# A change to a kernel

A Trainium2 kernel in raw Bass. Each change is traced through the code before it is run; then its result is given, and at the end why.

## The inputs

The reference program's inputs, by name, type and shape:

~~~text
x: float32 [2, 2048, 512]
ctx_1024: float32 [2, 154, 512]
mask_Bx1xSxS2_ik1: int32 [2, 1, 2048, 154]
L0_attn_w_qkv: float32 [1536, 512]
L0_attn_b_qkv: float32 [1536]
L0_attn_w_o: float32 [512, 512]
L0_attn_b_o: float32 [512]
L0_xattn_W_q: float32 [512, 512]
L0_xattn_b_q: float32 [512]
L0_xattn_W_k: float32 [512, 512]
L0_xattn_b_k: float32 [512]
L0_xattn_W_v: float32 [512, 512]
L0_xattn_b_v: float32 [512]
L0_xattn_W_o: float32 [512, 512]
L0_xattn_b_o: float32 [512]
L0_ffn_W_r: float32 [512, 512]
L0_ffn_W_k: float32 [512, 512]
L0_ffn_W_v: float32 [512, 512]
L0_ffn_mu_r: float32 [512]
L0_ffn_mu_k: float32 [512]
~~~

## The kernel

This version passes the check below. Parts that the changes do not touch are left out, as marked.

~~~python
import numpy as np
import concourse.bass as bass
from concourse import mybir
from concourse.alu_op_type import AluOpType as ALU
F32 = mybir.dt.float32
F32R = mybir.dt.float32r
I32 = mybir.dt.int32
ACT = mybir.ActivationFunctionType
P = 128
B, S, D = 2, 2048, 512
KT = D // P
CTX = 154
HEADS, DK = 16, D // 16
HPG = P // DK
# ... lines 15 to 17 left out
GT = 256
TPG = GT // P
NG = B * S // GT
# ... lines 21 to 24 left out
EPS = 1e-5
# ... lines 26 to 34 left out
        self.up = (self.sem, step)
    def at(self, n, k=None):
        return self.sem, (n * self.per + (self.per if k is None else k)) * self.step
class Map:
    def __init__(self, nc):
        self.nc, self.at, self.end = nc, -(-nc.sbuf_base // 32) * 32, nc.sbuf_usable_end
# ... lines 41 to 60 left out
def three_pass(pe, out, sta, mov, first=True, last=True):
    pe.matmul(out, sta[0], mov[0], start=first, stop=False, skip_group_check=True)
    pe.matmul(out, sta[0], mov[1], start=False, stop=False, skip_group_check=True)
    return pe.matmul(out, sta[1], mov[0], start=False, stop=last, skip_group_check=True)
# ... lines 65 to 70 left out
def prologue(nc, io, mem, banks, weights, kv, m_in, xt, x_ring, place, fold_in):
# ... lines 72 to 93 left out
    for b in range(B):
        row = b * CTX
        while row < b * CTX + P:
            n, to = min(b * CTX + P - row, P - row % P), row - b * CTX
            placements.append((v_first[to:to + n, b, :], v_raw[row % P:row % P + n, row // P, :]))
            row += n
    for j in range(HPG):
        for b in range(B):
            row = b * CTX + P
            while row < (b + 1) * CTX:
                n, to = min((b + 1) * CTX - row, P - row % P), j * DK + row - b * CTX - P
# ... lines 105 to 108 left out
    with ExitStack() as ctx:
        flag = lambda name, per=1, step=1: Flag(nc, ctx, name, per, step)
# ... lines 111 to 127 left out
        def sp_program(sp):
            def load(j):
                if j >= RING:
                    sp.wait_ge(*split_lo.at(j - RING))
                    sp.wait_ge(*summed.at(j - RING))
                sp.dma_start(x_in[j % RING][:], io["x_rows"][j * P:(j + 1) * P, :]).then_inc(*x_here[j % RING].up)
            for j in range(RING):
                load(j)
            sp.dma_start(ctx_t[:], wide("ctx_cols")).then_inc(*ctx_in.up)
            sp.dma_start(w_v[:], wide("cross_wv")).then_inc(*wv_in.up)
            sp.dma_start(w_k[:], wide("cross_wk")).then_inc(*wk_in.up)
            sp.dma_start(bv_row[:], io["rows"][3:4, :].broadcast_to([P, D])).then_inc(*bv_in.up)
            sp.dma_start(col_sb[:], io["cols"]).then_inc(*cols_in.up)
            for j in range(RING, 5 * RING):
                load(j)
            sp.wait_ge(*v_sum.at(0))
            sp.wait_ge(*zeroed.at(0))
            for dst, src in placements:
                sp.dma_start(dst, src).then_inc(*placed.up)
            for j in range(5 * RING, TILES):
                load(j)
            sp.wait_ge(*gram_mm.at(TILES - 1))
            sp.wait_ge(*split_lo.at(TILES - 1))
            sp.wait_ge(*summed.at(TILES - 1))
            sp.dma_start(xt_in[:], wide("x_cols")[:, :, 0:GT]).then_inc(*xt_here.up)
            sp.wait_ge(*placed.at(0))
        def act_program(act):
# ... lines 155 to 160 left out
            def weight_high(i):
                raw, hi, _ = weights[early[i]]
                act.wait_ge(*w_here[early[i]].at(0))
                act.activation(hi[:], raw[:], ACT.Copy).then_inc(*w_high.up)
            def take_sums(b):
                act.wait_ge(*gram_mm.at((b + 1) * HALF - 1))
                for i in range(1, KT, 2):
                    c0 = min(i * P, D - 2 * P)
                    act.activation(g[b][:, i, c0:D], gram[b][i][:, c0:D], ACT.Copy).then_inc(*g_act.up)
# ... lines 170 to 174 left out
            for r, name in enumerate(("self_bk", "self_bv", "self_bo")):
                act.dma_start(f[name][:], io["rows"][r:r + 1, :].broadcast_to([P, D])).then_inc(*fold_in.up)
# ... lines 177 to 198 left out
        def dve_program(dve):
            def low(*tiles):
                for j in tiles:
# ... lines 202 to 205 left out
                    dve.tensor_tensor(x_lo[i][:], x_in[i][:], f32(x_hi[i][:]), ALU.subtract).then_inc(*split_lo.up)
            def weight_low(i):
                raw, hi, lo = weights[early[i]]
                dve.wait_ge(*w_high.at(i))
                dve.tensor_tensor(lo[:], raw[:], f32(hi[:]), ALU.subtract).then_inc(*w_low.up)
            def take_sums(b):
                dve.wait_ge(*gram_mm.at((b + 1) * HALF - 1))
                for i in range(0, KT, 2):
                    c0 = min(i * P, D - 2 * P)
                    dve.tensor_copy(g[b][:, i, c0:D], gram[b][i][:, c0:D]).then_inc(*g_dve.up)
# ... lines 216 to 222 left out
            def take_t(*parts):
                for i in parts:
                    dve.wait_ge(*t_mm.at(0, i + 1))
                    dve.scalar_tensor_tensor(t[0][:, i, :], f["self_bv"][:], f["s_col"][:, 0, i:i + 1], t_bank[i][:],
                                             ALU.mult, ALU.add).then_inc(*t_ok.up)
            low(0, 1, 2, 3, 4, 5, 6, 7)
            dve.wait_ge(*bv_in.at(0))
            for r, (r0, rn) in enumerate(rows_of):
                dve.wait_ge(*v_mm.at(0, r + 1))
                dve.tensor_tensor(v_raw[0:rn, r, :], gram[1][r][0:rn, :], bv_row[0:rn, :],
                                  ALU.add).then_inc(*v_sum.up)
# ... lines 234 to 246 left out
            dve.tensor_scalar(s_part[:], f["self_bv"][:], float(S) / P, None, ALU.mult).then_inc(*s_part_ok.up)
            for k in range(KT):
                dve.wait_ge(*s_part_ok.at(0, k + 1))
                dve.scalar_tensor_tensor(s_part[:], f["self_wv"][:, k, :], f["s_col"][:, 0, k:k + 1], s_part[:],
                                         ALU.mult, ALU.add).then_inc(*s_part_ok.up)
# ... lines 252 to 259 left out
            for q in range(KT):
                dve.wait_ge(*u_ok.at(0, q + 1))
                if q == 0:
                    dve.tensor_scalar(c_part[:], u0[:, q, :], col_sb[:, q:q + 1], None, ALU.mult).then_inc(*c_part_ok.up)
                else:
                    dve.wait_ge(*c_part_ok.at(0, q))
                    dve.scalar_tensor_tensor(c_part[:], u0[:, q, :], col_sb[:, q:q + 1], c_part[:],
                                             ALU.mult, ALU.add).then_inc(*c_part_ok.up)
            take_sums(1)
            dve.wait_ge(*xt_high.at(0))
            dve.tensor_tensor(xt_lo[:], xt_in[:], f32(xt_hi[:]), ALU.subtract).then_inc(*xt_low.up)
            for i in range(KT):
                dve.wait_ge(*m_out.at(0, i + 1))
                dve.tensor_tensor(t[0][:, i, i * P:(i + 1) * P], t[0][:, i, i * P:(i + 1) * P], ident[:],
                                  ALU.add).then_inc(*m_eye.up)
                dve.wait_ge(*m_high.at(0, i + 1))
                dve.tensor_tensor(m_lo[:, i, :], t[0][:, i, :], f32(m_hi[:, i, :]), ALU.subtract).then_inc(*m_low.up)
            take_mirror(1)
            dve.wait_ge(*c_mm.at(0))
            dve.tensor_tensor(c_row[:], c_bank[:], f["self_bo"][:], ALU.add).then_inc(*c_ok.up)
        def pool_program(pool):
# ... lines 281 to 285 left out
            def add(j):
# ... lines 287 to 290 left out
                pool.tensor_tensor(x_sum[:, b, :], x_sum[:, b, :], x_in[j % RING][:], ALU.add).then_inc(*summed.up)
# ... lines 292 to 304 left out
        def pe_program(pe):
            def sums(*tiles):
                for j in tiles:
# ... lines 308 to 311 left out
                    for r in range(KT):
                        c0 = min(r * P, D - 2 * P)
                        cols = slice(r * P, (r + 1) * P)
# ... lines 315 to 363 left out
            for q in range(KT):
                cols = slice(q * P, (q + 1) * P)
# ... lines 366 to 390 left out
def main_tiles(mem):
# ... lines 392 to 399 left out
    tile["prob_t"] = mem.place("prob_t", [P, HPG + 1, GT])
    tile["ot_hi"], tile["ot_lo"] = mem.pair("o_t", [P, HG, GT])
    for i in range(2):
        tile[f"x2_{i}"] = mem.place(f"x2_{i}", [P, TPG, D])
    tile["x2t"] = mem.place("x2_t", [P, KT, 1 + GT])
    tile["diff"] = mem.place("diff", [P, KT, GT])
    tile["gate"] = mem.place("gate_then_y", [P, TPG, D])
    for g in "kr":
        tile["mix_" + g] = mem.raw_pair("mix_" + g, [P, KT, GT])
    relu = mem.shared("relu", [P, KT, GT])
    ka_hi = mem.place("k_act_hi", [P, KT, GT], F32R)
    square = mem.shared("square", [P, KT, GT])
    tile["k_act"] = relu, square, ka_hi, mem.place("k_act_lo", [P, KT, GT], F32R)
    return tile
def layers(nc, io, mem, tile, psum, weights, kv, m_in, xt, park, fold, out):
# ... lines 415 to 428 left out
    d0, d1 = (x[:] for x in psum[3:5])
    LAST = NG - 1
    rest_t, value = rv_bank[:, 0:GT], rv_bank[:, GT:2 * GT]
    live = lambda n: 0 <= n < NG
    batch = lambda n: n // GPB
    halves = lambda bank: bank[:].rearrange("p (k n) -> p k n", k=2)
    by_k = lambda bank: bank[:].rearrange("p (k n) -> p k n", k=KT)
    with ExitStack() as ctx:
        x1, prob, rest, x2 = ([tile[f"{x}{i}"] for i in range(2)] for x in ("x1_", "prob", "rest", "x2_"))
        q, pt, ot_hi, ot_lo, x2t, diff = (tile[x] for x in ("q", "prob_t", "ot_hi", "ot_lo", "x2t", "diff"))
        mixed, mix = ({g: tile["mix_" + g][part] for g in "kr"} for part in (0, slice(1, 3)))
        relu, square, ka_hi, ka_lo = tile["k_act"]
        gate = y3 = tile["gate"]
        mask_in = mem.place("mask_in", [P, TPG, CTX], I32)
        mask_add = [mem.place(f"mask_add{i}", [P, TPG, CTX]) for i in range(2)]
        norm = {k: (mem.place(f"stats_{k}", [P, TPG, 6]), mem.place(f"moments_{k}", [P, TPG, 2]),
                    mem.place(f"var_{k}", [P, TPG]), mem.place(f"rstd_{k}", [P, TPG])) for k in (1, 2, 3)}
        neg_half = mem.place("neg_half", [P, TPG])
        minus_one = mem.place("minus_one", [P, HPG])
        row_min, row_sum, row_inv = (mem.place(x, [P, 2, TPG, HPG]) for x in ("row_min", "row_sum", "row_inv"))
        two = {"y": (d1, d0), "x1": (d1, d0), "q": (d0, d1), "o": (d1, d0), "x2": (d0, d1), "k": (d0, d1), "r": (d1, d0),
               "v": (d0, d1)}
        free = [s_bank[:, i, :] for i in range(HPG)]
        last = {("o", LAST): (d0, d1), ("x2", LAST - 1): (d1, d0), ("r", LAST - 2): (d0, d1), ("r", LAST - 1): free[0:2],
                ("r", LAST): free[0:2], ("x2", LAST): free[2:4], ("v", LAST): free[2:4]}
        bank = lambda kind, n, i: last.get((kind, n), two[kind])[i]
        m_bank = (d0, d1, d1, d0)
        flag = lambda name, per=1, step=1: Flag(nc, ctx, name, per, step)
        setup = flag("constants", 4)
        w_here, w_hi_ok, w_lo_ok, bo_here = flag("wv_here", 1, 16), flag("wv_hi"), flag("wv_lo"), flag("bo_here", 1, 16)
        ft_mm, ft_ok = flag("fold_t_mm", KT), flag("fold_t_ok", KT)
        fs_part, fc_part = flag("fold_s_part", 1 + KT), flag("fold_c_part", KT)
        c_parked, m_parked = flag("c_parked", 1, 16), flag("m_parked", 1, 16)
        fkv_mm, fkv_ok = flag("fold_kv_mm"), flag("fold_kv_ok", 2 * KT)
        fu_mm, fu_ok, fc_mm, fc_ok = flag("fold_u_mm", KT), flag("fold_u_ok", KT), flag("fold_c_mm"), flag("fold_c_ok")
        fm_mm, fm_out, fm_eye = (flag(x, KT) for x in ("fold_m_mm", "fold_m_out", "fold_m_eye"))
# ... lines 465 to 467 left out
        y_mm, y_sum = flag("y_mm", TPG), flag("y_sum", TPG)
        ln_stat, ln_mom, ln_ok = ({k: flag(f"{x}{k}", TPG) for k in (1, 2, 3)} for x in ("stat", "mom", "ln"))
        ln_var, ln_rstd = ({k: flag(f"{x}{k}") for k in (1, 2, 3)} for x in ("var", "rstd"))
        tr1_mm, x1t_hi_ok, x1t_lo_ok, x1_bo = flag("tr1_mm", TPG), flag("x1t_hi", TPG), flag("x1t_lo", TPG), flag("x1_bo")
        q_mm, q_out = flag("q_mm", 2), flag("q_out", 2)
        mask_here, mask_ok = flag("mask_here", 1, 16), flag("mask_ok")
        s_mm = flag("s_mm", HG)
        s_min, p_exp, p_inv, p_norm, t_mm, t_out = (
            flag(x, UNITS) for x in ("s_min", "p_exp", "p_inv", "p_norm", "t_mm", "t_out"))
        rest_mm, rest_out, pv_mm, ot_hi_ok, ot_lo_ok = (
            flag(x, HG) for x in ("rest_mm", "rest_out", "pv_mm", "ot_hi", "ot_lo"))
        o_mm, o_sum = flag("o_mm", TPG), flag("o_sum", TPG)
        tr2_mm, x2t_out, carried, diff_ok = flag("tr2_mm", TPG), flag("x2t_out", TPG), flag("carried"), flag("diff_ok")
        mix_ok, mix_hi, mix_lo = ({g: flag(x + g) for g in "kr"} for x in ("mixed_ok_", "mix_hi_", "mix_lo_"))
# ... lines 482 to 487 stand in the diff
                    sp.wait_ge(*mask_ok.at(n - 1))
                sp.dma_start(mask_in[:], io["mask"][n * GT:(n + 1) * GT, :]
                             .rearrange("(t p) c -> p t c", p=P)).then_inc(*mask_here.up)
            def load_x(n):
                sp.wait_ge(*q_mm.at(n - 1))
                sp.dma_start(x_in[:], x_cols[:, :, n * GT:(n + 1) * GT]).then_inc(*x_here.up)
            def load_batch(b):
                sp.wait_ge(*c_parked.at(0))
                sp.wait_ge(*m_parked.at(0))
                sp.wait_ge(*y_mm.at(b * GPB - 1))
                sp.dma_start(m_raw[:], m_park.rearrange("p (k n) -> p k n", k=KT)).then_inc(*m_here.up)
                sp.wait_ge(*y_sum.at(b * GPB - 1))
                sp.dma_start(c_row[:], c_park).then_inc(*c_here.up)
            def store(n):
                sp.wait_ge(*ln_ok[3].at(n))
                sp.dma_start(out[n * GT:(n + 1) * GT, :].rearrange("(t p) d -> p t d", p=P),
                             y3[:]).then_inc(*out_kept.up)
            load_mask(0)
            sp.dma_start(bo_row[:], io["rows"][4:5, :].broadcast_to([P, D])).then_inc(*bo_here.up)
            for n in range(-1, NG + 3):
                a, e = n + 1, n - 2
# ... lines 509 to 515 stand in the diff
                if live(a + 1):
                    load_mask(a + 1)
                    load_x(a + 1)
                if n == 1:
                    sp.wait_ge(*fm_eye.at(0))
                    sp.dma_start(m_park.rearrange("p (k n) -> p k n", k=KT), t1[:]).then_inc(*m_parked.up)
# ... lines 522 to 528 stand in the diff
                act.activation(w["ffn_wv"][0][:], raw["ffn_wv"][:], ACT.Copy).then_inc(*w_hi_ok.up)
            def take_u(*parts):
                for k in parts:
                    act.wait_ge(*fu_mm.at(0, k + 1))
                    act.activation(u1[:, k, :], (d1, d0)[k % 2][:], ACT.Copy).then_inc(*fu_ok.up)
            def take_m(i):
                act.wait_ge(*fm_mm.at(0, i + 1))
                act.activation(t1[:, i, :], m_bank[i], ACT.Copy).then_inc(*fm_out.up)
            def x_high(n):
                act.wait_ge(*x_here.at(n - 1))
                act.activation(xt_hi[:], x_in[:], ACT.Copy).then_inc(*x_hi_ok.up)
            def x1t_high(n, t):
                act.wait_ge(*tr1_mm.at(n, t + 1))
                act.activation(xt_hi[:, :, t * P:(t + 1) * P], by_k(bank("x1", n, t)), ACT.Copy).then_inc(*x1t_hi_ok.up)
            def take_q(n, h):
# ... lines 544 to 546 left out
                for i in range(2):
                    g = 2 * h + i
                    m = act.activation(q[:, g, :], bank("q", n, h)[:, i * GT:(i + 1) * GT], ACT.Identity, bias=bq[:, g:g + 1])
                m.then_inc(*q_out.up)
            def exponentials(n, g, t):
                buf = g % 2
                act.wait_ge(*s_min.at(n, g * TPG + t + 1))
                for h in range(HPG):
                    keys = prob[buf][:, t, h * CTX:(h + 1) * CTX]
                    m = act.activation(keys, keys, ACT.Exp, bias=row_min[:, buf, t, h:h + 1], scale=-1.0,
                                       accum_out=row_sum[:, buf, t, h:h + 1])
                m.then_inc(*p_exp.up)
            def take_turned(n, g, t):
                act.wait_ge(*t_mm.at(n, g * TPG + t + 1))
# ... lines 561 to 572 left out
            def k_relu_half(n, h):
                kt2 = slice(2 * h, 2 * h + 2)
# ... lines 575 to 577 left out
                elif h == 0:
                    act.wait_ge(*m_parked.at(0))
                act.activation(relu[:, kt2, :], halves(bank("k", n, h)), ACT.Relu).then_inc(*k_relu.up)
            def k_high(n, h):
                kt2 = slice(2 * h, 2 * h + 2)
                act.wait_ge(*k_sq.at(n, h + 1))
                act.activation(ka_hi[:, kt2, :], square[:, kt2, :], ACT.Copy).then_inc(*ka_hi_ok.up)
            def r_gate(n, t):
                act.wait_ge(*r_mm.at(n, t + 1))
                if n:
                    act.wait_ge(*out_kept.at(n - 1))
                act.activation(gate[:, t, :], bank("r", n, t)[:], ACT.Tanh, scale=0.5).then_inc(*r_out.up)
            def turned_x2(n, t):
                act.wait_ge(*tr2_mm.at(n, t + 1))
                act.wait_ge(*carried.at(n))
                act.activation(x2t[:, :, 1 + t * P:1 + (t + 1) * P], by_k(bank("x2", n, t)),
                               ACT.Copy).then_inc(*x2t_out.up)
# ... lines 595 to 691 left out
            r_gate(LAST - 2, 0)
# ... lines 693 to 697 left out
            r_gate(LAST - 2, 1)
# ... lines 699 to 701 left out
            o_high(LAST, 2)
            take_turned(LAST, 3, 0)
            mix_high(LAST - 1, "k")
            take_turned(LAST, 3, 1)
            take_rest(LAST, 3)
            k_relu_half(LAST - 1, 0)
            o_high(LAST, 3)
            k_high(LAST - 1, 0)
# ... lines 710 to 719 stand in the diff
                k_relu_half(LAST, h)
                k_high(LAST, h)
            for t in range(TPG):
                r_gate(LAST, t)
        def dve_program(dve):
            def weight_low():
                dve.wait_ge(*w_hi_ok.at(0))
                dve.tensor_tensor(w["ffn_wv"][1][:], raw["ffn_wv"][:], f32(w["ffn_wv"][0][:]),
                                  ALU.subtract).then_inc(*w_lo_ok.up)
            def take_t():
                for i in range(KT):
                    dve.wait_ge(*ft_mm.at(0, i + 1))
                    dve.scalar_tensor_tensor(t1[:, i, :], fold["self_bv"][:], s_col[:, 1, i:i + 1], s_bank[:, i, :],
                                             ALU.mult, ALU.add).then_inc(*ft_ok.up)
            def sum_weights():
                dve.tensor_scalar(s_part[:], fold["self_bv"][:], float(S) / P, None, ALU.mult).then_inc(*fs_part.up)
                for k in range(KT):
                    dve.wait_ge(*fs_part.at(0, k + 1))
                    dve.scalar_tensor_tensor(s_part[:], fold["self_wv"][:, k, :], s_col[:, 1, k:k + 1], s_part[:],
                                             ALU.mult, ALU.add).then_inc(*fs_part.up)
            def take_kv():
                dve.wait_ge(*fkv_mm.at(0))
                for k, r, c in head_blocks():
                    dve.tensor_copy(kv_t1[r, k, r], d0[r, c]).then_inc(*fkv_ok.up)
            def bias_u():
                for k in range(KT):
                    dve.wait_ge(*fu_ok.at(0, k + 1))
                    if k == 0:
                        dve.tensor_scalar(c_part[:], u1[:, k, :], col_sb[:, k:k + 1], None, ALU.mult).then_inc(*fc_part.up)
                    else:
                        dve.wait_ge(*fc_part.at(0, k))
                        dve.scalar_tensor_tensor(c_part[:], u1[:, k, :], col_sb[:, k:k + 1], c_part[:],
                                                 ALU.mult, ALU.add).then_inc(*fc_part.up)
            def take_c():
                dve.wait_ge(*fc_mm.at(0))
                dve.tensor_tensor(fold["c_row"][:], d1[:], fold["self_bo"][:], ALU.add).then_inc(*fc_ok.up)
            def add_one():
                for i in range(KT):
                    cols = slice(i * P, (i + 1) * P)
                    dve.wait_ge(*fm_out.at(0, i + 1))
                    dve.tensor_tensor(t1[:, i, cols], t1[:, i, cols], ident[:], ALU.add).then_inc(*fm_eye.up)
            def make_mask(n):
                dve.wait_ge(*mask_here.at(n))
                dve.tensor_scalar(mask_add[n % 2][:], mask_in[:], 0.0, NEG, ALU.is_equal, ALU.mult).then_inc(*mask_ok.up)
            def moments(key, n, t, rows):
                st, mo, var, _ = norm[key]
                dve.bn_stats(st[:, t, :], rows[:, t, :]).then_inc(*ln_stat[key].up)
                dve.wait_ge(*ln_stat[key].at(n, t + 1))
                dve.bn_aggr(mo[:, t, :], st[:, t, :]).then_inc(*ln_mom[key].up)
                if t == TPG - 1:
                    dve.wait_ge(*ln_mom[key].at(n))
                    if n:
                        dve.wait_ge(*ln_rstd[key].at(n - 1))
                    dve.tensor_scalar(var[:], mo[:, :, 1], EPS, None, ALU.add).then_inc(*ln_var[key].up)
            def normalise(key, n, rows):
                _, mo, _, rs = norm[key]
                dve.wait_ge(*ln_rstd[key].at(n))
                for t in range(TPG):
                    dve.tensor_scalar(rows[:, t, :], rows[:, t, :], mo[:, t, 0:1], rs[:, t:t + 1],
                                      ALU.subtract, ALU.mult).then_inc(*ln_ok[key].up)
            def y_finish(n, t):
                rows = x1[n % 2]
# ... lines 782 to 784 left out
                dve.tensor_tensor(rows[:, t, :], bank("y", n, t)[:], c_row[:], ALU.add).then_inc(*y_sum.up)
                dve.wait_ge(*y_sum.at(n, t + 1))
                moments(1, n, t, rows)
            def x1t_low(n, t):
                cols = slice(t * P, (t + 1) * P)
                dve.wait_ge(*x1t_hi_ok.at(n, t + 1))
                dve.tensor_tensor(xt_lo[:, :, cols], by_k(bank("x1", n, t)), f32(xt_hi[:, :, cols]),
                                  ALU.subtract).then_inc(*x1t_lo_ok.up)
# ... lines 793 to 802 left out
            def o_low(n, g):
                dve.wait_ge(*ot_hi_ok.at(n, g + 1))
                dve.tensor_tensor(ot_lo[:, g, :], value, f32(ot_hi[:, g, :]), ALU.subtract).then_inc(*ot_lo_ok.up)
            def o_finish(n, t):
                rows = x2[n % 2]
                dve.wait_ge(*o_mm.at(n, t + 1))
                dve.wait_ge(*x1_bo.at(n))
                dve.tensor_tensor(rows[:, t, :], bank("o", n, t)[:], x1[n % 2][:, t, :], ALU.add).then_inc(*o_sum.up)
                dve.wait_ge(*o_sum.at(n, t + 1))
                moments(2, n, t, rows)
            def carry(n):
                first, last = x2t[:, :, 0:1], x2t[:, :, GT:GT + 1]
# ... lines 815 to 817 left out
                if n % GPB == 0:
                    dve.memset(first, 0.0).then_inc(*carried.up)
                else:
                    dve.tensor_copy(first, last).then_inc(*carried.up)
            def difference(n):
                dve.wait_ge(*x2t_out.at(n))
                dve.wait_ge(*carried.at(n))
                dve.tensor_tensor(diff[:], x2t[:, :, 1:1 + GT], x2t[:, :, 0:GT], ALU.subtract).then_inc(*diff_ok.up)
            def blend(n, g):
                c0 = {"k": 5 * KT, "r": 4 * KT}[g]
                dve.wait_ge(*diff_ok.at(n))
                if n == 0 and g == "r":
                    dve.wait_ge(*c_parked.at(0))
                elif n:
                    dve.wait_ge(*{"k": k_mm, "r": r_mm}[g].at(n - 1))
                for k in range(KT):
                    m = dve.scalar_tensor_tensor(mixed[g][:, k, :], diff[:, k, :], col_sb[:, c0 + k:c0 + k + 1],
                                                 x2t[:, k, 0:GT], ALU.mult, ALU.add)
                m.then_inc(*mix_ok[g].up)
            def k_mix_low(n):
                dve.wait_ge(*mix_hi["k"].at(n))
                dve.tensor_tensor(mix["k"][1][:], mixed["k"][:], f32(mix["k"][0][:]),
                                  ALU.subtract).then_inc(*mix_lo["k"].up)
            def k_square(n, h):
                kt2 = slice(2 * h, 2 * h + 2)
                dve.wait_ge(*k_relu.at(n, h + 1))
                dve.scalar_tensor_tensor(square[:, kt2, :], halves(bank("k", n, h)), 0.0, relu[:, kt2, :],
                                         ALU.max, ALU.mult).then_inc(*k_sq.up)
            def k_low(n, h):
                kt2 = slice(2 * h, 2 * h + 2)
                dve.wait_ge(*ka_hi_ok.at(n, h + 1))
                dve.tensor_tensor(ka_lo[:, kt2, :], square[:, kt2, :], f32(ka_hi[:, kt2, :]),
                                  ALU.subtract).then_inc(*ka_lo_ok.up)
            def v_finish(n, t):
                dve.wait_ge(*r_out.at(n, t + 1))
                dve.wait_ge(*v_mm.at(n, t + 1))
                dve.scalar_tensor_tensor(y3[:, t, :], gate[:, t, :], 1.0, bank("v", n, t)[:], ALU.add,
                                         ALU.mult).then_inc(*v_out.up)
                dve.wait_ge(*v_out.at(n, t + 1))
                dve.scalar_tensor_tensor(y3[:, t, :], y3[:, t, :], 0.5, x2[n % 2][:, t, :], ALU.mult,
# ... lines 858 to 863 stand in the diff
            for n in range(-1, LAST):
                a, f, e = n + 1, n - 1, n - 2
                if live(e - 1):
                    v_finish(e - 1, 1)
                if live(f):
                    o_low(f, 3)
                if live(e):
                    k_square(e, 0)
# ... lines 872 to 875 left out
                if live(e):
                    k_low(e, 0)
# ... lines 878 to 883 left out
                if live(e - 1):
                    normalise(3, e - 1, y3)
# ... lines 886 to 888 left out
                if live(f):
                    normalise(2, f, x2[f % 2])
# ... lines 891 to 899 left out
                normalise(1, a, x1[a % 2])
# ... lines 901 to 908 left out
                if live(f):
                    blend(f, "r")
# ... lines 911 to 921 left out
                if live(e):
                    k_low(e, 1)
# ... lines 924 to 929 left out
                if a == GPB - 1:
                    dve.wait_ge(*m_hi_ok.at(0))
                    dve.tensor_tensor(m_lo[:], m_raw[:], f32(m_hi[:]), ALU.subtract).then_inc(*m_lo_ok.up)
# ... lines 933 to 936 left out
                if live(e):
                    v_finish(e, 0)
            v_finish(LAST - 3, 1)
            o_low(LAST - 1, 3)
            k_square(LAST - 2, 0)
            masked_min(LAST, 1, 0)
            k_low(LAST - 2, 0)
            masked_min(LAST, 1, 1)
            normalise(3, LAST - 3, y3)
            for t in range(TPG):
# ... lines 947 to 949 left out
            normalise(2, LAST - 1, x2[(LAST - 1) % 2])
            k_square(LAST - 2, 1)
            masked_min(LAST, 2, 1)
            k_low(LAST - 2, 1)
# ... lines 954 to 957 left out
            blend(LAST - 1, "k")
            v_finish(LAST - 2, 0)
            o_low(LAST, 2)
            k_mix_low(LAST - 1)
            blend(LAST - 1, "r")
            carry(LAST)
            v_finish(LAST - 2, 1)
            k_square(LAST - 1, 0)
            o_low(LAST, 3)
            k_low(LAST - 1, 0)
            normalise(3, LAST - 2, y3)
            k_square(LAST - 1, 1)
            k_low(LAST - 1, 1)
            for t in range(TPG):
                o_finish(LAST, t)
# ... lines 973 to 990 stand in the diff
                pool.tensor_tensor(xt_lo[:], x_in[:], f32(xt_hi[:]), ALU.subtract).then_inc(*x_lo_ok.up)
            def scale(key, n):
                _, _, var, rs = norm[key]
                pool.wait_ge(*ln_var[key].at(n))
                if n:
                    pool.wait_ge(*ln_ok[key].at(n - 1))
                pool.tensor_tensor(rs[:], var[:], neg_half[:], ALU.pow).then_inc(*ln_rstd[key].up)
            def weigh(n, g, t):
                buf, u = g % 2, g * TPG + t
# ... lines 1000 to 1003 left out
                pool.tensor_tensor(row_inv[:, buf, t, :], row_sum[:, buf, t, :], minus_one[:],
                                   ALU.pow).then_inc(*p_inv.up)
# ... lines 1006 to 1008 left out
                pool.tensor_tensor(after, keys[:, :, P:CTX], inv.broadcast_to([P, HPG, CTX - P]), ALU.mult)
                pool.tensor_tensor(keys[:, :, 0:P], keys[:, :, 0:P], inv.broadcast_to([P, HPG, P]),
                                   ALU.mult).then_inc(*p_norm.up)
            def r_mix_low(n):
                pool.wait_ge(*mix_hi["r"].at(n))
                pool.tensor_tensor(mix["r"][1][:], mixed["r"][:], f32(mix["r"][0][:]),
                                   ALU.subtract).then_inc(*mix_lo["r"].up)
            def add_bias(n):
                rows = x1[n % 2]
# ... lines 1018 to 1023 stand in the diff
            pool.memset(neg_half[:], -0.5).then_inc(*setup.up)
            pool.wait_ge(*setup.at(0))
            pool.wait_ge(*bo_here.at(0))
            for n in range(-1, LAST):
                a, f, e = n + 1, n - 1, n - 2
                if live(e - 1):
                    scale(3, e - 1)
                if a:
# ... lines 1032 to 1035 left out
                if live(f):
                    scale(2, f)
                if live(n):
                    weigh(n, 2, 0)
                scale(1, a)
                if live(n):
                    weigh(n, 2, 1)
                if live(f):
                    r_mix_low(f)
# ... lines 1045 to 1048 left out
                weigh(a, 0, 0)
                weigh(a, 0, 1)
            scale(3, LAST - 3)
            for t in range(TPG):
                weigh(LAST, 1, t)
            scale(2, LAST - 1)
            for g in (2, 3):
                for t in range(TPG):
                    weigh(LAST, g, t)
# ... lines 1058 to 1066 stand in the diff
                for k in range(KT):
                    m = three_pass(pe, to[:], (sta[0][:, k, cols], sta[1][:, k, cols]),
                                   (mov[0][:, k, :], mov[1][:, k, :]), first=(k == 0), last=(k == KT - 1))
                return m
            def column_product(to, weight, mov, h):
                for i in range(2):
                    cols = slice((2 * h + i) * P, (2 * h + i + 1) * P)
                    for k in range(KT):
                        m = three_pass(pe, to[:, i * GT:(i + 1) * GT], (weight[0][:, k, cols], weight[1][:, k, cols]),
                                       (mov[0][:, k, :], mov[1][:, k, :]), first=(k == 0), last=(k == KT - 1))
                return m
            def turn(to, rows, t):
                for k in range(KT):
                    m = pe.transpose(to[:, k * P:(k + 1) * P], rows[:, t, k * P:(k + 1) * P], ident[:])
                return m
            def fold_t(*parts):
                for i in parts:
# ... lines 1084 to 1087 left out
            def fold_kv():
# ... lines 1089 to 1091 left out
                for c in range(KT):
                    cols = slice(c * P, (c + 1) * P)
                    for k in range(KT):
                        pe.matmul(d0[:, cols], t1[:, k, cols], fold["self_wk"][:, k, cols], start=(k == 0), stop=False)
                    m = pe.matmul(d0[:, cols], s_part[:, cols], fold["self_bk"][:, cols], start=False, stop=True)
                m.then_inc(*fkv_mm.up)
            def fold_u(*parts):
                for c in parts:
# ... lines 1100 to 1102 left out
                    elif c >= 2:
                        pe.wait_ge(*fu_ok.at(0, c - 1))
                    pe.matmul((d1, d0)[c % 2][:], kv_t1[:, c, :], fold["self_wo"][:, c, :],
# ... lines 1106 to 1110 left out
            def fold_m(i):
                if i < 2:
                    pe.wait_ge(*q_out.at(1, i + 1))
                elif i == 2:
# ... lines 1115 to 1121 left out
            def y_product(n, t):
# ... lines 1123 to 1131 left out
                row_product(bank("y", n, t), (xt_hi, xt_lo), (m_hi, m_lo), t).then_inc(*y_mm.up)
            def x1_turn(n, t):
                pe.wait_ge(*ln_ok[1].at(n, t + 1))
                if t == 0 and n >= 2:
                    pe.wait_ge(*x2t_out.at(n - 2, 2))
                elif n == 1:
                    pe.wait_ge(*fc_ok.at(0))
                if t == 1 and n >= 3:
                    pe.wait_ge(*r_out.at(n - 3, 2))
                elif t == 1 and n == 2:
                    pe.wait_ge(*x2t_out.at(0, 1))
                turn(bank("x1", n, t), x1[n % 2], t).then_inc(*tr1_mm.up)
            def q_product(n, h):
# ... lines 1145 to 1147 left out
                column_product(bank("q", n, h), w["cross_wq"], (xt_hi, xt_lo), h).then_inc(*q_mm.up)
            def scores(n, g):
                pe.wait_ge(*q_out.at(n, g // 2 + 1))
                if n + g:
                    pe.wait_ge(*s_min.at(n, g * TPG))
                else:
                    pe.wait_ge(*ft_ok.at(0))
                for t in range(TPG):
                    for h in range(HPG):
                        rows, b = slice(h * DK, (h + 1) * DK), batch(n)
# ... lines 1158 to 1174 left out
            def values(n, g):
                pe.wait_ge(*t_out.at(n, (g + 1) * TPG))
# ... lines 1177 to 1181 left out
                for h in range(HPG):
                    cols = slice((g * HPG + h) * DK, (g * HPG + h + 1) * DK)
# ... lines 1184 to 1186 left out
            def o_product(n, t):
# ... lines 1188 to 1191 left out
                elif t == 0 and n >= 2:
                    pe.wait_ge(*v_out.at(n - 2, 2))
                elif t == 0 and n:
                    pe.wait_ge(*q_out.at(n + 1, 2))
                elif n:
# ... lines 1197 to 1199 left out
                row_product(bank("o", n, t), (ot_hi, ot_lo), w["cross_wo"], t).then_inc(*o_mm.up)
            def x2_turn(n, t):
                pe.wait_ge(*ln_ok[2].at(n, t + 1))
                if n == LAST:
                    pe.wait_ge(*s_min.at(n))
                elif t == 0 and n == LAST - 1:
                    pe.wait_ge(*k_sq.at(n - 1, 2))
                elif t == 0:
                    pe.wait_ge(*y_sum.at(n + 2, 2))
                elif n:
                    pe.wait_ge(*r_out.at(n - 1, 1))
                else:
                    pe.wait_ge(*fm_out.at(0, 3))
                turn(bank("x2", n, t), x2[n % 2], t).then_inc(*tr2_mm.up)
            def k_product(n, h):
# ... lines 1215 to 1217 left out
                elif h == 0:
                    pe.wait_ge(*fm_out.at(0, 4))
                elif h == 1 and n >= LAST - 1:
                    pe.wait_ge(*v_out.at(n - 1, 2))
                elif h == 1 and n == LAST - 2:
                    pe.wait_ge(*o_sum.at(n + 1, 1))
                elif h == 1:
                    pe.wait_ge(*x1t_lo_ok.at(n + 3, 1))
                column_product(bank("k", n, h), w["ffn_wk"], mix["k"], h).then_inc(*k_mm.up)
            def r_product(n, t):
                if t == 0:
                    pe.wait_ge(*mix_lo["r"].at(n))
                if n == LAST:
                    pe.wait_ge(*r_out.at(n - 1, t + 1))
                elif n == LAST - 1:
                    pe.wait_ge(*s_min.at(LAST))
                elif t == 0 and n == LAST - 2:
                    pe.wait_ge(*o_sum.at(n + 1, 2))
                elif t == 0:
                    pe.wait_ge(*y_sum.at(n + 3, 1))
                else:
                    pe.wait_ge(*x2t_out.at(n + 1, 1))
                row_product(bank("r", n, t), mix["r"], w["ffn_wr"], t).then_inc(*r_mm.up)
            def v_product(n, t):
# ... lines 1242 to 1250 stand in the diff
                elif t == 0:
                    pe.wait_ge(*x2t_out.at(n + 1, 2))
# ... lines 1253 to 1258 stand in the diff
                    k_product(e, 0)
                if n == 0:
                    fold_kv()
                if live(n):
                    scores(n, 1)
                    transposes(n, 0, 0)
                if n == 0:
                    fold_u(0, 1)
# ... lines 1267 to 1288 left out
                if live(e):
                    r_product(e, 0)
# ... lines 1291 to 1296 left out
                if live(e):
                    r_product(e, 1)
# ... lines 1299 to 1326 left out
                if live(e):
                    v_product(e, 0)
# ... lines 1329 to 1332 left out
                if live(e):
                    v_product(e, 1)
# ... lines 1335 to 1347 left out
            r_product(LAST - 2, 0)
# ... lines 1349 to 1353 left out
            r_product(LAST - 2, 1)
            transposes(LAST, 2, 1)
            v_product(LAST - 2, 0)
            values(LAST, 2)
            transposes(LAST, 3, 0)
            v_product(LAST - 2, 1)
            transposes(LAST, 3, 1)
            k_product(LAST - 1, 0)
            values(LAST, 3)
            k_product(LAST - 1, 1)
# ... lines 1364 to 1379 stand in the diff
            dve_program(nc.vector)
            pool_program(nc.gpsimd)
            pe_program(nc.tensor)
def decoder_layer(nc, whole, io, out):
    from contextlib import ExitStack
    m_park = nc.dram_tensor("m_scratch", (P, KT * D), F32, kind="Internal").ap()
    c_park = nc.dram_tensor("c_scratch", (P, D), F32, kind="Internal").ap()
    mem = Map(nc)
    ident = mem.place("ident", [P, P])
    ones = mem.place("ones", [P, P])
    col_sb = mem.place("cols", [P, len(COLS) * KT])
    s_col = mem.place("s_col", [P, B, KT])
    kt = mem.place("kt", [P, KT, B * CTX])
    v_first = mem.place("v_first", [P, B, D])
    v_rest = mem.place("v_rest", [P, B, HG, P])
    c_row = mem.place("c_row", [P, D])
    bo_row = mem.place("cross_bo_row", [P, D])
    weights = {name: mem.raw_pair(name, [P, KT, D]) for name in ("cross_wq",) + LATE_WEIGHTS}
    ring_at = mem.at
    m = mem.raw_pair("m", [P, KT, D])
    xt = mem.raw_pair("xt", [P, KT, GT])
    main_at, mem.at = mem.at, ring_at
    x_ring = [(mem.place(f"x_rows{i}", [P, D]), *mem.pair(f"x_rows{i}", [P, D])) for i in range(RING)]
    assert mem.at <= main_at
    mem.at = main_at
# ... lines 1405 to 1408 left out
    square, row, narrow = [P, KT, D], [P, D], [P, KT, P]
    fold = {"self_wv": mem.over("o_t_hi", "self_wv", square), "self_wk": mem.over("x2_0", "self_wk", square),
            "self_wo": mem.over("ffn_wv_hi", "self_wo", square), "self_wq": mem.over("ffn_wv_lo", "self_wq", square),
            "self_bk": mem.over("x2_t", "self_bk", row), "self_bv": mem.over("x2_t", "self_bv", row, 2 * KB),
            "self_bo": mem.over("mix_r_hi", "self_bo", row), "c_part": mem.over("mix_r_hi", "c_part", row, 2 * KB),
            "c_row": mem.over("mix_r_lo", "c_row1", row), "s_part": mem.over("mix_r_lo", "s_part", row),
# ... lines 1415 to 1419 left out
    place = {"ctx_t": mem.over("x1_0", "ctx_t", [P, KT, B * CTX]), "cross_wk": mem.over("x1_0", "cross_wk", square, 5 * KB),
             "cross_wv": mem.over("x1_0", "cross_wv", square, 13 * KB), "bv_row": mem.over("x1_0", "bv_row", row, 21 * KB),
             "v_raw": mem.over("diff", "v_raw", [P, V_TILES, D]), "x_sum": mem.over("prob_t", "x_sum", [P, B, D]),
             "fold": fold}
    assert 5 * KB >= KT * B * CTX * 4 and mem.spots["x1_0"] + 23 * KB <= mem.spots["prob_t"]
    assert mem.spots["diff"] + V_TILES * D * 4 <= mem.spots["mix_k_hi"]
# ... lines 1426 to 1430 left out
    with ExitStack() as ctx:
        psum = [ctx.enter_context(nc.psum_tensor(name, shape, F32)) for name, shape in
# ... lines 1433 to 1435 left out
def kernel(**inputs):
# ... lines 1437 to 1445 left out
    cols = {"self_bq": b_q, "self_bv": b_v, "cross_bq": a["L0_xattn_b_q"], "cross_bk": a["L0_xattn_b_k"],
            "mu_r": a["L0_ffn_mu_r"], "mu_k": a["L0_ffn_mu_k"]}
    rows = {"self_bk": b_k, "self_bv_row": b_v, "self_bo": a["L0_attn_b_o"], "cross_bv": a["L0_xattn_b_v"],
# ... lines 1449 to 1468 left out
~~~

## The check

Each version is built for the chip and then run in the instruction-level simulator with its race detector on. The run must end, and the outputs must be finite and agree with the reference within bounds. A version can fail by a data race, a semaphore race, a deadlock, NaN or inf, wrong values, a read of memory that it has not written, or a refusal by the build. The simulator fills memory that was never written with NaN and refuses most reads of bytes that still belong to an earlier tile. The race detector takes semaphore waits and drains, with what follows from them, as order. Queue order serves between TensorE's matmuls and transposes, except in the row-tile case below; on another engine it does not order a compute instruction's write after an earlier compute instruction's read, whatever the distance. It also counts as data races, when nothing orders them, two engines on one PSUM bank and 32-partition quadrant, reads included; two matmuls from different row tiles of one tiling mode into one bank and quadrant; and two Pool instructions in which different Q7 cores both read or both write the same 16 partitions, the cores being counted from each operand's start partition. A wait on an engine's compute instruction covers its earlier compute instructions. Most reads of SBUF or PSUM bytes last written under another tensor's name are refused, padding included.

## Change 1, to the kernel above

~~~diff
--- before.py
+++ after.py
@@ -482,6 +482,10 @@
         k_mm, k_relu, k_sq, ka_hi_ok, ka_lo_ok = (flag(x, 2) for x in ("k_mm", "k_relu", "k_sq", "ka_hi", "ka_lo"))
         r_mm, r_out, v_mm, v_out, v_sum = (flag(x, TPG) for x in ("r_mm", "r_out", "v_mm", "v_out", "v_sum"))
         out_kept = flag("out_kept", 1, 16)
+        parts = ((0, slice(0, D)), (1, slice(0, D // 2)), (1, slice(D // 2, D)))
+        end_mm, end_gated, end_sum, end_stat = (flag(x, len(parts)) for x in ("end_mm", "end_gated", "end_sum", "end_stat"))
+        end_mom, end_var, end_rstd, end_ok = (flag(x, TPG) for x in ("end_mom", "end_var", "end_rstd", "end_ok"))
+        end_kept = flag("end_kept", TPG, 16)
         def sp_program(sp):
             def load_mask(n):
                 if n:
@@ -509,7 +513,7 @@
                 if n == 1:
                     sp.wait_ge(*fc_ok.at(0))
                     sp.dma_start(c_park, fold["c_row"][:]).then_inc(*c_parked.up)
-                if live(e - 1):
+                if live(e - 1) and e - 1 < LAST:
                     store(e - 1)
                 if live(a) and a % GPB == GPB - 1 and a + 1 < NG:
                     load_batch(batch(a) + 1)
@@ -522,7 +526,12 @@
                     sp.wait_ge(*fm_mm.at(0))
                     sp.dma_start(raw["ffn_wv"][:], io["ffn_wv"].rearrange("(k p) n -> p k n", p=P)).then_inc(*w_here.up)
             sp.wait_ge(*bo_here.at(0))
-            sp.wait_ge(*out_kept.at(NG - 1))
+            for t in range(TPG):
+                row = LAST * GT + t * P
+                sp.wait_ge(*end_ok.at(0, t + 1))
+                sp.dma_start(out[row:row + P, :], y3[:, t, :]).then_inc(*end_kept.up)
+            sp.wait_ge(*out_kept.at(LAST - 1))
+            sp.wait_ge(*end_kept.at(0))
         def act_program(act):
             def weight_high():
                 act.wait_ge(*w_here.at(0))
@@ -710,10 +719,10 @@
             k_relu_half(LAST - 1, 1)
             k_high(LAST - 1, 1)
             mix_high(LAST - 1, "r")
-            for t in range(TPG):
-                r_gate(LAST - 1, t)
+            r_gate(LAST - 1, 0)
             for t in range(TPG):
                 turned_x2(LAST, t)
+            r_gate(LAST - 1, 1)
             for g in "kr":
                 mix_high(LAST, g)
             for h in range(2):
@@ -858,6 +867,32 @@
                                          ALU.add).then_inc(*v_sum.up)
                 dve.wait_ge(*v_sum.at(n, t + 1))
                 moments(3, n, t, y3)
+            def end_finish(i):
+                t, cols = parts[i]
+                st, mo, var, _ = norm[3]
+                dve.wait_ge(*r_out.at(LAST, t + 1))
+                dve.wait_ge(*end_mm.at(0, i + 1))
+                dve.scalar_tensor_tensor(y3[:, t, cols], gate[:, t, cols], 1.0, bank("v", LAST, t)[:, cols], ALU.add,
+                                         ALU.mult).then_inc(*end_gated.up)
+                dve.wait_ge(*end_gated.at(0, i + 1))
+                dve.scalar_tensor_tensor(y3[:, t, cols], y3[:, t, cols], 0.5, x2[LAST % 2][:, t, cols], ALU.mult,
+                                         ALU.add).then_inc(*end_sum.up)
+                dve.wait_ge(*end_sum.at(0, i + 1))
+                if i == 1:
+                    dve.wait_ge(*end_mom.at(0, 1))
+                dve.bn_stats(st[:, i // 2, :], y3[:, t, cols]).then_inc(*end_stat.up)
+                if i != 1:
+                    dve.wait_ge(*end_stat.at(0, i + 1))
+                    dve.bn_aggr(mo[:, t, :], st[:, 0, :] if t == 0 else st[:].rearrange("p t s -> p (t s)")).then_inc(
+                        *end_mom.up)
+                    dve.wait_ge(*end_mom.at(0, t + 1))
+                    dve.wait_ge(*ln_rstd[3].at(LAST - 1))
+                    dve.tensor_scalar(var[:, t:t + 1], mo[:, t, 1:2], EPS, None, ALU.add).then_inc(*end_var.up)
+            def end_normalise(t):
+                _, mo, _, rs = norm[3]
+                dve.wait_ge(*end_rstd.at(0, t + 1))
+                dve.tensor_scalar(y3[:, t, :], y3[:, t, :], mo[:, t, 0:1], rs[:, t:t + 1],
+                                  ALU.subtract, ALU.mult).then_inc(*end_ok.up)
             dve.wait_ge(*setup.at(0))
             make_mask(0)
             sum_weights()
@@ -973,18 +1008,18 @@
             normalise(2, LAST, x2[LAST % 2])
             difference(LAST)
             blend(LAST, "k")
-            v_finish(LAST - 1, 0)
+            blend(LAST, "r")
             k_mix_low(LAST)
-            v_finish(LAST - 1, 1)
-            blend(LAST, "r")
-            k_square(LAST, 0)
-            k_low(LAST, 0)
+            for t in range(TPG):
+                v_finish(LAST - 1, t)
             normalise(3, LAST - 1, y3)
-            k_square(LAST, 1)
-            k_low(LAST, 1)
+            for h in range(2):
+                k_square(LAST, h)
+                k_low(LAST, h)
+            for i in range(len(parts)):
+                end_finish(i)
             for t in range(TPG):
-                v_finish(LAST, t)
-            normalise(3, LAST, y3)
+                end_normalise(t)
         def pool_program(pool):
             def x_low(n):
                 pool.wait_ge(*x_hi_ok.at(n - 1))
@@ -1018,6 +1053,11 @@
                 pool.wait_ge(*tr1_mm.at(n))
                 pool.tensor_tensor(rows[:], rows[:], bo_row[:].unsqueeze(1).broadcast_to([P, TPG, D]),
                                    ALU.add).then_inc(*x1_bo.up)
+            def end_scale(t):
+                _, _, var, rs = norm[3]
+                pool.wait_ge(*end_var.at(0, t + 1))
+                pool.wait_ge(*ln_ok[3].at(LAST - 1))
+                pool.tensor_tensor(rs[:, t:t + 1], var[:, t:t + 1], neg_half[:, t:t + 1], ALU.pow).then_inc(*end_rstd.up)
             for t in rest:
                 pool.memset(t[:], 0.0).then_inc(*setup.up)
             pool.memset(minus_one[:], -1.0).then_inc(*setup.up)
@@ -1058,9 +1098,10 @@
             scale(3, LAST - 2)
             r_mix_low(LAST - 1)
             scale(2, LAST)
+            r_mix_low(LAST)
             scale(3, LAST - 1)
-            r_mix_low(LAST)
-            scale(3, LAST)
+            for t in range(TPG):
+                end_scale(t)
         def pe_program(pe):
             def row_product(to, sta, mov, t):
                 cols = slice(t * P, (t + 1) * P)
@@ -1242,9 +1283,7 @@
                 if n + t == 0:
                     pe.wait_ge(*w_lo_ok.at(0))
                 pe.wait_ge(*ka_lo_ok.at(n))
-                if n == LAST:
-                    pe.wait_ge(*x2t_out.at(n, t + 1))
-                elif n == LAST - 1:
+                if n == LAST - 1:
                     pe.wait_ge(*o_sum.at(LAST, t + 1))
                 elif n < LAST - 2:
                     pe.wait_ge(*q_out.at(n + 3, t + 1))
@@ -1253,6 +1292,16 @@
                 else:
                     pe.wait_ge(*r_out.at(n, 2))
                 row_product(bank("v", n, t), (ka_hi, ka_lo), w["ffn_wv"], t).then_inc(*v_mm.up)
+            def end_product():
+                pe.wait_ge(*ka_lo_ok.at(LAST))
+                pe.wait_ge(*x2t_out.at(LAST))
+                for t, cols in parts:
+                    rows = slice(t * P, (t + 1) * P)
+                    for k in range(KT):
+                        m = three_pass(pe, bank("v", LAST, t)[:, cols], (ka_hi[:, k, rows], ka_lo[:, k, rows]),
+                                       (w["ffn_wv"][0][:, k, cols], w["ffn_wv"][1][:, k, cols]),
+                                       first=(k == 0), last=(k == KT - 1))
+                    m.then_inc(*end_mm.up)
             for n in range(-1, LAST):
                 a, f, e = n + 1, n - 1, n - 2
                 if live(e):
@@ -1364,16 +1413,16 @@
             o_product(LAST, 0)
             o_product(LAST, 1)
             r_product(LAST - 1, 0)
-            r_product(LAST - 1, 1)
             x2_turn(LAST, 0)
             x2_turn(LAST, 1)
+            r_product(LAST - 1, 1)
             v_product(LAST - 1, 0)
             v_product(LAST - 1, 1)
             for h in range(2):
                 k_product(LAST, h)
-            for product in (r_product, v_product):
-                for t in range(TPG):
-                    product(LAST, t)
+            for t in range(TPG):
+                r_product(LAST, t)
+            end_product()
         with nc.Block():
             sp_program(nc.sync)
             act_program(nc.scalar)
~~~

### Trace

1. The hunks, in order.
- Flags: new `parts` = (0, 0:512), (1, 0:256), (1, 256:512); flags `end_mm`, `end_gated`, `end_sum`, `end_stat` (per 3), `end_mom`, `end_var`, `end_rstd`, `end_ok` (per 2), `end_kept` (per 2, step 16).
- SP loop: `store(LAST)` is dropped.
- SP tail: two stores of `y3[:, t, :]` on `end_kept`; final waits on `out_kept.at(LAST - 1)` and `end_kept.at(0)`.
- ACT tail: `r_gate(LAST - 1, 1)` moves behind the two `turned_x2(LAST, t)`.
- DVE: new `end_finish`, `end_normalise`; touch `y3`/`gate`, `norm[3]`, `bank("v", LAST, t)`, `x2[1]`.
- DVE tail: reordered; `v_finish(LAST, t)` and `normalise(3, LAST)` replaced.
- Pool: new `end_scale`; `r_mix_low(LAST)` moves ahead of `scale(3, LAST - 1)`.
- PE: `v_product` loses its `n == LAST` branch; new `end_product`; `r_product(LAST - 1, 1)` moves behind `x2_turn(LAST, t)`.

2. Numbers. NG = 2·2048/256 = 16, LAST = 15, TPG = 2, KT = 4. `at(n, k)` = (n·per + k)·step, with k defaulting to per. `("v", LAST): free[2:4]`, so t = 0 uses `s_bank[:, 2, :]` and t = 1 uses `s_bank[:, 3, :]`. The shape of `s_bank` stands in left-out lines. A slice `s_bank[:, i, :]` is combined with `t1[:, i, :]` in `take_t` and receives a `row_product` of D = 512 fp32 columns, which is 2048 bytes per partition: one whole bank per slice.

3. `end_product`, run by hand. It waits `ka_lo_ok` ≥ 32 and `x2t_out` ≥ 32, then issues three groups of 4·3 = 12 matmuls.
- Part 0: `free[2][:, 0:512]`, then `end_mm` = 1.
- Part 1: `free[3][:, 0:256]`, then `end_mm` = 2.
- Part 2: `free[3][:, 256:512]`, then `end_mm` = 3.
No wait stands between the groups. Output partitions are 0 to 127 (`rows` is 128 wide), so all four quadrants are written. Parts 1 and 2 lie in the same bank, bytes 0 to 1023 and 1024 to 2047.

4. Does the `start=first` of part 2 spoil part 1? The Trainium skill, "PSUM — Partial Sum Buffer", states that the first matmul of a group clears the written-bits over the bank but leaves the data, and that matmuls complete in program order. Part 1 has finished its 12 matmuls before part 2 begins and receives none later, so its sums stay intact.

5. `end_finish` against `end_product`.
- i = 0: waits `r_out` ≥ 31 and `end_mm` ≥ 1, reads `free[2]`. PE is meanwhile on `free[3]`, another bank, and writes `free[2]` no more. Closed.
- i = 1: t = 1; waits `r_out.at(15, 2)` = 32 and `end_mm.at(0, 2)` = 2, then reads `bank("v", LAST, 1)[:, 0:256]`.
- i = 2: waits `end_mm` ≥ 3, after every matmul. Closed.
Is the read at i = 1 ordered against the 12 matmuls of part 2 into `free[3][:, 256:512]`? `end_mm` ≥ 2 covers parts 0 and 1 only. `r_out` ≥ 32 comes from `r_gate(15, 1)`, which follows `r_mm.at(15, 2)`; `r_product(LAST, 1)` precedes `end_product` on PE, so that wait says nothing of part 2. The other waits met in i = 0 (`end_gated`, `end_sum`, `end_stat`, `end_mom`, `ln_rstd[3].at(14)`) come from DVE and Pool, none downstream of `end_mm` = 3. In the other direction, part 2 waits on nothing from DVE. The same page states that a different address in the same bank and quadrant still collides, and the check counts two engines on one bank and quadrant as a data race. The DVE read and the part 2 writes are unordered on every schedule.

6. Can a deadlock come first? The moved PE and ACT lines: `x2_turn(15, t)` needs `ln_ok[2].at(15, t + 1)` and `s_min.at(15)`; `turned_x2(15, t)` needs `tr2_mm` and `carried.at(15)`, issued earlier on DVE. `r_product(14, 1)` needs `s_min.at(15)` only; `r_gate(14, 1)` follows it. DVE's `blend(15, "r")` waits `r_mm.at(14)` = 30, met by `r_product(14, 1)`, which needs no later DVE work. `v_product(14, t)` needs `ka_lo_ok.at(14)` and `o_sum.at(15, t + 1)`, both earlier on DVE. `k_product(15, 1)` waits `v_out.at(14, 2)`, raised by `v_finish(14, 1)`, which precedes `k_square(15, 0)`. Pool: `r_mix_low(15)` needs `mix_high(15, "r")`, after `blend(15, "r")`; then `scale(3, 14)` feeds `normalise(3, 14)`. ACT reaches `mix_high(15, "r")` without `ln_ok[3].at(14)`. `r_gate(15, t)` waits `out_kept.at(14)` = 240, from `store(14)` (n = 17 gives e − 1 = 14 < 15). The chain has no cycle in the printed lines; the waits inside `mix_high` and `carry` are left out.

7. `blend(15, "r")` moved earlier. It overwrites `mixed["r"]`, read by `mix_high(14, "r")` and `r_mix_low(14)`. Its wait `r_mm.at(14)` follows `r_product(14, 0)`, which waited `mix_lo["r"].at(14)`, itself after `mix_hi["r"].at(14)`. Both readers are covered.

8. `free[2]`, `free[3]` before `end_product`: last read by `turned_x2(15, t)`. The removed branch waited `x2t_out.at(15, t + 1)`; the new `x2t_out.at(LAST)` = 32 covers both reads.

9. `norm[3]` tiles. `st[:, i // 2, :]` is slot 0 for i = 0 and 1, slot 1 for i = 2. At i = 1, `end_mom.at(0, 1)` orders the rewrite of slot 0 after the `bn_aggr` of t = 0. At i = 2, `end_stat` ≥ 3 precedes the 12-wide `bn_aggr`; whether the builder accepts a 12-wide input the Trainium skill does not say. Earlier readers of `st` and `mo` in group 14: `r_out` ≥ 31 follows `out_kept.at(14)`, which follows `ln_ok[3].at(14)`, after them all. The same chain orders the `gate` write after `store(14)`. `var[:, t]` waits `ln_rstd[3].at(14)`; `rs[:, t]` waits `ln_ok[3].at(14)`; `end_normalise(t)` waits `end_rstd` ≥ t + 1, downstream of `end_var`, `end_mom`, `end_sum`.

10. Pool neighbours. `r_mix_low(15)` and `scale(3, 14)` share no tensor. `end_scale(0)` and `end_scale(1)` touch different columns, and all operands start at partition 0, so each core keeps its own 16 partitions. `end_scale(0)` is after `scale(3, 14)` through `end_var`.

11. Stores. `end_ok` ≥ 1 releases rows 3840 to 3967, `end_ok` ≥ 2 rows 3968 to 4095. `end_kept` is waited only at 2·16 = 32, the full count of both DMAs, so no partial count can meet it. `out_kept` ends at 15·16 = 240, equal to `at(14)`. Nine semaphores are added; the total cannot be formed from the printed lines.

12. Weighing. The semaphore counts, the reordered tails and the statistics tiles close on printed waits. The build-time unknowns (12-wide `bn_aggr`, semaphore total) show no fault in the printed lines. The one fault found is step 5: the DVE read of `free[3][:, 0:256]` at `end_mm` ≥ 2 has no order against the PE writes to `free[3][:, 256:512]` in the same bank and quadrants. The run is expected to fail there as a PSUM bank conflict.

Verdict before the run: it fails with a data race (chance of passing: 7 in 100).

### Result

The version failed with a data race.

~~~text
PsumBankConflict: PSUM bank conflict (core 0): DVE READ(scores) and the earlier PE WRITE(scores) both use PSUM bank 3, partitions 0-31, and nothing orders them: the earlier instruction is PE instruction #5548 and engine DVE is only synchronized with PE instructions through #5536.
Prior Instruction I-12866 :  PE Matmult out=[dt.float32@scores_set+1792:[[2048, 128], [1, 256]]] in=[dt.float32r@ffn_wv_hi_70_set+1792:[[2048, 128], [1, 256]], dt.float32r@k_act_lo_115_set+896:[[1024, 128], [1, 128]]] start_tensor_calc=False stop_tensor_calc=True tile_size=(128, 128) tile_position=(0, 0)  update:S[end_mm]++1
Current Instruction I-5734 : DVE TensorScalarPtr wait:S[end_mm]>=2 out=[dt.float32@gate_then_y_105_set+512:[[1024, 128], [1, 256]]] in=[dt.float32@gate_then_y_105_set+512:[[1024, 128], [1, 256]], 1, dt.float32@scores_set+1536:[[2048, 128], [1, 256]]] op0=AluOpType.add reverse0=False op1=AluOpType.mult reverse1=False apply_transpose=False is_tensor_scalar_addr=False is_scalar_tensor_tensor=True is_tensor_tensor_scan=False negate_second_output=False  update:S[end_gated]++1
~~~

## Trying a fix

Step 5 found this fault. In the message, PE #5548 is the last of part 2's 12 matmuls, at offset 1792 = 3·512 + 256; DVE reads from 1536 and is synchronized only through #5536, part 1's last. Part 2 needs another bank; `d0` is idle by then, so the split survives.

~~~diff
--- before.py
+++ after.py
@@ -484,4 +484,5 @@
         out_kept = flag("out_kept", 1, 16)
         parts = ((0, slice(0, D)), (1, slice(0, D // 2)), (1, slice(D // 2, D)))
+        end_bank = (bank("v", LAST, 0), bank("v", LAST, 1), d0)
         end_mm, end_gated, end_sum, end_stat = (flag(x, len(parts)) for x in ("end_mm", "end_gated", "end_sum", "end_stat"))
         end_mom, end_var, end_rstd, end_ok = (flag(x, TPG) for x in ("end_mom", "end_var", "end_rstd", "end_ok"))
@@ -873,5 +874,5 @@
                 dve.wait_ge(*r_out.at(LAST, t + 1))
                 dve.wait_ge(*end_mm.at(0, i + 1))
-                dve.scalar_tensor_tensor(y3[:, t, cols], gate[:, t, cols], 1.0, bank("v", LAST, t)[:, cols], ALU.add,
+                dve.scalar_tensor_tensor(y3[:, t, cols], gate[:, t, cols], 1.0, end_bank[i][:, cols], ALU.add,
                                          ALU.mult).then_inc(*end_gated.up)
                 dve.wait_ge(*end_gated.at(0, i + 1))
@@ -1296,8 +1297,8 @@
                 pe.wait_ge(*ka_lo_ok.at(LAST))
                 pe.wait_ge(*x2t_out.at(LAST))
-                for t, cols in parts:
+                for i, (t, cols) in enumerate(parts):
                     rows = slice(t * P, (t + 1) * P)
                     for k in range(KT):
-                        m = three_pass(pe, bank("v", LAST, t)[:, cols], (ka_hi[:, k, rows], ka_lo[:, k, rows]),
+                        m = three_pass(pe, end_bank[i][:, cols], (ka_hi[:, k, rows], ka_lo[:, k, rows]),
                                        (w["ffn_wv"][0][:, k, cols], w["ffn_wv"][1][:, k, cols]),
                                        first=(k == 0), last=(k == KT - 1))
~~~

Each part now has its own bank, so the read at `end_mm` ≥ 2 meets no PE write. `d0` last held `k_product(LAST, 0)`; `ka_lo_ok` ≥ 32 follows `k_square`, which waited for the `k_relu` reader, so both readers are done. No count or space changes. The first fault may have hidden one in the 12-wide `bn_aggr` or in the later stores, but their printed waits close. Chance of passing: 88 in 100.

The patched version passed the check.

The run confirms that the three parts, each in its own bank, pass the whole check, the tail behind the first fault included; the patched version was not run on a chip. The patch cures the fault, adds no wait and keeps the column split with its early read. It gives up nothing of the change: the one cost is that the tail also uses `d0`. The printed code shows no second place to mend.

## Why change 1 failed

The deciding rule is in the Trainium skill, "PSUM — Partial Sum Buffer": two engines on one bank and quadrant collide even at disjoint columns. The page reports an error status and mostly wrong reads when they overlap in time, so a chip would be harmed on any run in which they do (not run). Before the change each t had one product in its own bank, and `v_finish` waited for all of it through `v_mm.at(n, t + 1)`.

The trace in hindsight. Step 5 decided it, and it holds. Step 2 inferred one bank per `s_bank` slice from its uses, the shape being left out; the message's offsets and row step bear that out. Step 6 rested partly on left-out waits in `mix_high` and `carry`. The patched version leaves the reordered tails, the 12-wide `bn_aggr`, the nine new flags and the two last stores as the change wrote them, and it passed. So the build accepts them, and together they neither deadlock nor give wrong values in the simulator; none of these hunks was tested alone.

To carry over. When a matmul product is split into column parts so that another engine can start reading early, check the PSUM bank of each part: a read released by part i must not share a bank and quadrant with a later part, even at disjoint columns, unless that later part is ordered after the read.
